# A change to a kernel

A Trainium2 kernel in raw Bass. Each change is traced through the code before it is run; then its result is given, and at the end why.

## The inputs

From the reference program:

~~~python
kernel_name = 'mk_vit_tower_cls_d1_tok_img768_r4_720362'
~~~

The reference program's inputs, by name, type and shape:

~~~text
x: float32 [16, 3, 96, 96]
cls_tok: float32 [1, 1, 192]
L0_tok_W_emb: float32 [768, 192]
L0_tok_b_emb: float32 [192]
L0_tok_pos_embedding: float32 [1, 37, 192]
L0_tok_cls_token: float32 [1, 1, 192]
L0_attn_qkv_w: float32 [576, 192]
L0_attn_out_w: float32 [192, 192]
L0_attn_anchor_q: float32 [1, 12, 192]
L0_attn_w_local: float32 []
L0_attn_w_stride: float32 []
L0_attn_w_global: float32 []
L0_ffn_Wg: float32 [192, 8]
L0_ffn_W1: float32 [8, 192, 768]
L0_ffn_b1: float32 [8, 768]
L0_ffn_W2: float32 [8, 768, 192]
L0_ffn_b2: float32 [8, 192]
~~~

## The kernel

This version passes the check below. Parts that the changes do not touch are left out, as marked.

~~~python
from contextlib import ExitStack
import numpy as np
import concourse.bass as bass
from concourse import mybir
F32 = mybir.dt.float32
F32R = mybir.dt.float32r
I32 = mybir.dt.int32
U32 = mybir.dt.uint32
ALU = mybir.AluOpType
ACT = mybir.ActivationFunctionType
AX = mybir.AxisListType
IMAGES = 16
CH, SIDE, PATCH = 3, 96, 16
GRID = SIDE // PATCH
D = 192
SEQ = GRID * GRID + 2
TOK = IMAGES * SEQ
PER = 3
GTOK = PER * SEQ
GROUPS = -(-IMAGES // PER)
# ... lines 21 to 27 left out
KV = 2 * PER * TW
# ... lines 29 to 31 left out
E, DF = 8, 768
FCH = DF // 128
TOP = 2
SLOTS = 128
REGION = -(-TOK // SLOTS)
EXTRA = (TOP * TOK - 1) // SLOTS
TILES = E + EXTRA
EMPTY = E * REGION
PASS = DF // 2
AHEAD = 4
WARM = 30
HEAD = 128
TAIL = D - HEAD
# ... lines 45 to 51 stand in the diff
NY = 3
SPREAD = 2
BLOCKS = -(-TOK // 128)
SPREAD_BANKS = (0, 1, 2, 3, 7)
EPS_LN = 1e-5
EPS_DEN = 1e-6
ROWS = IMAGES * GRID
def group(g):
    n = min(PER, IMAGES - PER * g)
    return g * GTOK, n * SEQ, n
CONSTS = {
    "ident": (128, 128),
    "band": (GTOK + 1, GTOK),
    "blk": (HALF, HALF),
    "ablk": (HA, HALF),
    "parity": (HALF, 2),
    "pair": (HALF, TW),
    "vmask": (GTOK, 2 * PER),
    "strided": (GTOK, GTOK),
    "tri": (GTOK, E * E),
# ... lines 72 to 78 stand in the diff
    "tile": (1, EXTRA * E),
}
OFF = {}
_at = 0
for _n, (_p, _c) in CONSTS.items():
    OFF[_n] = _at
    _at += _c
LOADED = _at
CONST_COLS = _at + TOK
def constants():
    c = np.zeros((128, CONST_COLS), np.float32)
    def put(name, a):
        p, n = CONSTS[name]
        c[:p, OFF[name]:OFF[name] + n] = a.reshape(p, n)
    put("ident", np.eye(128))
    j, s = np.arange(GTOK)[:, None], np.arange(GTOK)[None, :]
    same = j // SEQ == s // SEQ
    band = same & (j >= s - WIN // 2) & (j < s + WIN - WIN // 2)
    pos = np.arange(GTOK) % SEQ
    padded = np.maximum(0, WIN // 2 - pos) + np.maximum(0, pos + (WIN - WIN // 2) - SEQ)
    put("band", np.concatenate([band, padded[None]], 0))
    h = np.arange(HALF) // HD
    put("blk", h[:, None] == h[None, :])
    put("parity", h[:, None] % 2 == np.arange(2)[None, :])
    put("pair", h[:, None] % 2 == (np.arange(TW) // HD)[None, :])
    put("ablk", (np.arange(HA) // ANCH)[:, None] == h[None, :])
    img = (np.arange(GTOK) // SEQ)[:, None] == np.arange(PER)[None, :]
    strided = img & ((np.arange(GTOK) % SEQ % STRIDE) == 0)[:, None]
    put("vmask", np.stack([strided, img], 1))
    put("strided", same & ((np.arange(GTOK) % SEQ % STRIDE) == 0)[:, None])
    e = np.arange(E)
    put("tri", np.broadcast_to((e[:, None] > e[None, :])[None], (GTOK, E, E)))
# ... lines 111 to 118 stand in the diff
    put("tile", np.broadcast_to(np.arange(EXTRA)[:, None], (EXTRA, E)))
    c[:, LOADED:] = np.arange(TOK)
    return c
def build(nc, x, cls_tok, w_emb, b_emb, pos_emb, cls0, qkv_w, out_w, anchor_q, w_loc, w_str, w_glo,
          wg, w1, b1, w2, b2, consts, out):
    sent = nc.dram_tensor("sent", (EMPTY + 1, SLOTS, ROW), F32).ap()
    sums = [nc.dram_tensor(f"sums{i}", (TOK + SLOTS, D), F32).ap() for i in range(2)]
    halves = nc.dram_tensor("halves", (2, E, DF), F32).ap()
    with ExitStack() as ctx:
        def pool(stack):
            def sb(name, shape, dt=F32):
                return stack.enter_context(nc.sbuf_tensor(name, shape, dt))
            return sb
        def sem(name):
            return ctx.enter_context(nc.semaphore(name))
        psum = ctx.enter_context(nc.psum_tensor("ps", [128, 8, 512], F32))
        ps = [psum[:, i, :] for i in range(8)]
# ... lines 136 to 145 left out
        row = sb("row", [GTOK, GROUPS, TOP, ROW])
        blank = sb("blank", [SLOTS, ROW])
# ... lines 148 to 158 left out
        sel = sb("sel", [GTOK, GROUPS, TOP, E])
        both = sb("both", [GTOK, GROUPS, E])
        run = sb("run", [GTOK, GROUPS + 1, E])
        pick = sb("pick", [GTOK, TOP, E])
        index = sb("index", [GTOK, GROUPS, TOP], U32)
# ... lines 164 to 181 left out
        pairw = sb("pairw", [HALF, 2 * PER, TW])
# ... lines 183 to 188 left out
        xhT = sb("xhT", [HALF + 1, 2, TOK])
# ... lines 190 to 196 left out
        posa = sb("posa", [SEQ, D])
        posb = sb("posb", [SEQ, D])
        xT = sb("xT", [128, KCH, TOK])
# ... lines 200 to 204 left out
        vm = sb("vm", [GTOK, 2, 2, PAIRS, 2 * PER, TW])
        kT = sb("kT", [HALF, 3, 2, GTOK + PER])
# ... lines 207 to 211 left out
        kvb = sb("kvb", [HALF, 2, 2, 2 * PER, TW])
# ... lines 213 to 215 left out
        reca = sb("reca", [HA, 2, 2, PER])
# ... lines 217 to 222 left out
        cT = sb("cT", [E, TOK])
        first = sb("first", [128, GROUPS, D])
        counts = sb("counts", [1, E])
        full = sb("full", [1, E, REGION - 1])
        tiles = sb("tiles", [1, 4, E])
        ge = sb("ge", [1, 2, EXTRA, E])
        tabf = sb("tabf", [1, 2, EXTRA])
        tab = sb("tab", [1, 2, EXTRA], I32)
        xs = sb("xs", [SLOTS, NS, ROW])
        xhi = sb("xhi", [128, 2, 2, SLOTS], F32R)
        xlo = sb("xlo", [128, 2, SLOTS], F32R)
        xend = sb("xend", [END, 2, SLOTS], F32R)
        hid = sb("hid", [SLOTS, DF])
        hidT = sb("hidT", [128, FCH, SLOTS])
        ys = sb("ys", [SLOTS, NY, D])
        token = sb("token", [SLOTS, TOK])
        which = sb("which", [SLOTS, SPREAD])
        hot = sb("hot", [SLOTS, SPREAD, TOK])
# ... lines 241 to 243 left out
        def const(name):
            p, n = CONSTS[name]
            return cst[:p, OFF[name]:OFF[name] + n]
        ident = const("ident")
        blk = const("blk")
        ablk = const("ablk")
        parity = const("parity")
        band = const("band")
        vmask = const("vmask")
        tri = const("tri")
        strided = const("strided")
        before = const("before")
# ... lines 256 to 261 left out
        pos_in = sem("pos_in")
        anc_in = sem("anc_in")
        wv_in = sem("wv_in")
        wg_in = sem("wg_in")
        w1_in = sem("w1_in")
        b1_in = sem("b1_in")
        bias_out = sem("bias_out")
        bias_in = sem("bias_in")
        dup_in = [sem(f"dup_in{i}") for i in range(len(REPEATS))]
        w2_in = sem("w2_in")
# ... lines 272 to 278 stand in the diff
        last_in = [sem(f"last_in{i}") for i in range(2)]
        added = [sem(f"added{i}") for i in range(2)]
        xs_in = [sem(f"xs_in{i}") for i in range(NS)]
        out_done = sem("out_done")
        pe_patch_turned = sem("pe_patch_turned")
        pe_base = sem("pe_base")
        pe_weights_turned = sem("pe_weights_turned")
        pe_embedded = sem("pe_embedded")
        pe_xhat_turned = sem("pe_xhat_turned")
        pe_qk = sem("pe_qk")
# ... lines 289 to 300 left out
        pe_places = sem("pe_places")
# ... lines 302 to 330 left out
        dv_places = sem("dv_places")
# ... lines 332 to 335 left out
        dv_tab = sem("dv_tab")
# ... lines 337 to 354 left out
        ac_x2 = sem("ac_x2")
# ... lines 356 to 384 left out
        gp_row = sem("gp_row")
        block = ctx.enter_context(nc.Block())
        def patches_of(wh, k):
            return xT[:, k, :].rearrange("p (b s) -> p b s", s=SEQ)[:, :, 2:SEQ].rearrange(
# ... lines 389 to 393 left out
        def load_rows(engine, c, i):
            engine.dma_start(ximg[i * IMAGES:(i + 1) * IMAGES, c].rearrange("p y w -> p (y w)"),
                             x.rearrange("b c (i y) w -> c i b (y w)", y=PATCH)[c, i]).then_inc(x_in[c], 16)
        def turned(u):
            return ps[u % 4][:, 0:3 * ROWS].rearrange("p (w i b) -> p w i b", w=3, b=IMAGES)
# ... lines 399 to 402 left out
        def place_bank(g):
            return {DIRECT - 1: ps[2], GROUPS - 1: ps[7]}.get(g, ps[4])
# ... lines 405 to 414 left out
        def store_block(engine, b):
            n = min(128, TOK - 128 * b)
# ... lines 417 to 423 left out
        def _(sp):
# ... lines 425 to 433 left out
            sp.dma_start(posa[1:SEQ, :], pos_emb[0]).then_inc(pos_in, 16)
            sp.dma_start(posb[1:2, :], cls0.rearrange("a b d -> (a b) d")).then_inc(pos_in, 16)
            sp.dma_start(posb[2:SEQ, :], b_emb.partition_broadcast(SEQ - 2)).then_inc(pos_in, 16)
# ... lines 437 to 444 left out
            for e in range(0, E, 2):
                sp.dma_start(w1s[:, e:e + 2, 0], w1[e:e + 2, 0:HEAD].rearrange("e p f -> p e f")).then_inc(w1_in, 16)
                sp.dma_start(w1s[0:TAIL, e:e + 2, 1], w1[e:e + 2, HEAD:D].rearrange("e p f -> p e f")).then_inc(w1_in, 16)
            sp.wait_ge(gp_blank, 1)
            sp.dma_start(sent.rearrange("r p c -> p r c"),
                         blank[:].unsqueeze(1).broadcast_to([SLOTS, EMPTY + 1, ROW])).then_inc(sent_blank, 16)
            sp.dma_start(sums[1][TOK:], blank[:, 0:D]).then_inc(sums_in, 16)
            sp.dma_start(sums[0][0:128 * BLOCKS].rearrange("(b p) c -> p b c", p=128),
                         blank[:, 0:D].unsqueeze(1).broadcast_to([128, BLOCKS, D])).then_inc(sums_zero, 16)
            sp.dma_start(sums[0][128 * BLOCKS:], blank[0:TOK + SLOTS - 128 * BLOCKS, 0:D]).then_inc(sums_zero, 16)
# ... lines 455 to 461 left out
            sp.dma_start(halves[1], b1lo.bitcast(F32)).then_inc(bias_out, 16)
            sp.wait_ge(bias_out, 32)
            sp.dma_start(w1s[TAIL:TAIL + 1, :, 1, :], halves[0:1]).then_inc(bias_in, 16)
            sp.dma_start(w1s[BIAS_LO:END, :, 1, :], halves[1:2]).then_inc(bias_in, 16)
            attention_over(sp)
            sp.dma_start(token[:], consts[:, LOADED:]).then_inc(token_in, 16)
            def repeat_high(e):
                sp.wait_ge(ac_w1_high, e + 1)
                batch = [e in b for b in REPEATS].index(True)
                sp.dma_start(w1hi[TAIL:128, e, 1, :].bitcast(F32), w1hi[0:TAIL, e, 1, :].bitcast(F32)).then_inc(dup_in[batch], 16)
# ... lines 472 to 478 stand in the diff
                    source = sent[j * REGION]
                else:
                    place_of = sp.value_load(tab[0:1, 1, j - E:j - E + 1], min_val=0, max_val=EMPTY)
                    source = sent[bass.ds(place_of, 1)].rearrange("r p c -> (r p) c")
                sp.dma_start(xs[:, j % NS, :], source).then_inc(xs_in[j % NS], 16)
            for j in range(3):
                load_tile(j)
            for e in REPEATS[1]:
                repeat_high(e)
            for j in range(3, NS):
                load_tile(j)
            for g in range(GROUPS):
                t0, n, _ = group(g)
                sp.wait_ge(dv_first, g + 1)
                sp.dma_start(sums[1][t0:t0 + n, :], first[0:n, g, :]).then_inc(sums_in, 16)
            for e in range(AHEAD, E):
# ... lines 495 to 502 stand in the diff
            for j in (TILES - SPREAD - 2, TILES - SPREAD - 1):
                table = j % 2
                sp.wait_ge(added[table], scatters_done(j))
                sp.dma_start(before_last[table][:, 0:BLOCKS - 1],
                             sums[table][0:128 * (BLOCKS - 1)].rearrange("(b p) c -> p b c", p=128)).then_inc(last_in[table], 16)
                sp.dma_start(before_last[table][0:TOK - 128 * (BLOCKS - 1), BLOCKS - 1],
                             sums[table][128 * (BLOCKS - 1):TOK]).then_inc(last_in[table], 16)
            for b in range(0, BLOCKS, 2):
                store_block(sp, b)
            sp.wait_ge(out_done, 16 * BLOCKS)
        @block.tensor
        def _(pe):
            def hold_clock(bank, count):
                for _ in range(count):
                    pe.matmul(bank[:, 0:128], ones[:, 0:128], ones[:, 0:128], start=True, stop=True)
            pe.wait_ge(dv_one, 1)
            hold_clock(ps[4], WARM)
# ... lines 520 to 548 left out
            for k in range(KCH):
                turn_patches(k)
                if k == 1:
                    hold_clock(ps[4], 10)
                if k >= 2:
                    first_parts(k - 2)
                if k == 3:
                    hold_clock(ps[4], 4)
# ... lines 557 to 559 left out
            for k, part in enumerate((posa, posb)):
                last = pe.matmul(ps[5][0:GTOK, 0:D], const("repeat"), part[:], start=(k == 0), stop=(k == 1))
# ... lines 562 to 606 left out
            hold_clock(ps[1], 2)
            xhat_turn(0)
            hold_clock(ps[1], 2)
# ... lines 610 to 637 left out
            def outputs(g, i):
# ... lines 639 to 653 left out
                for kind in range(2):
                    for b in range(imgs):
                        cols = slice(b * SEQ, (b + 1) * SEQ)
                        for r in range(PAIRS):
                            rows = slice(TW * r, TW * (r + 1))
                            last = pe.matmul(ps[7][rows, i * GTOK + b * SEQ:i * GTOK + (b + 1) * SEQ],
                                             kvb[rows, g % 2, i, kind * PER + b, :], qx[rows, g % 2, kind, i, cols],
# ... lines 661 to 674 left out
            def turn_keys(g):
                t0, n, imgs = group(g)
                pe.wait_ge(ac_v, g + 1)
                for i in range(2):
                    keys = ktok[0:n, g % KS, i * HALF:(i + 1) * HALF]
                    c = i * (GTOK + PER)
                    pe.transpose(ps[3][0:HALF, c:c + n], keys, ident[0:n, 0:n])
                    last = pe.matmul(ps[3][0:HALF, c + n:c + n + imgs], keys, vmask[0:n, PER:PER + imgs], start=True, stop=True)
                last.then_inc(pe_keys_turned, 1)
            def turn_queries(g):
# ... lines 685 to 693 left out
                if g == 0:
                    pe.wait_ge(ac_keys_turned, 2)
                    hold_clock(ps[3], 3)
# ... lines 697 to 703 left out
            def through_anchors(g):
# ... lines 705 to 716 left out
                for i in range(2):
                    last = pe.matmul(ps[0][0:HA, 256 + i * PER:256 + i * PER + imgs], aq[:, i, :], kT[:, g % 3, i, n:n + imgs],
# ... lines 719 to 731 left out
            def scores(g, i):
                t0, n, _ = group(g)
                if i == 0:
# ... lines 735 to 738 left out
                    if g >= 4:
                        pe.wait_ge(dv_places, g - 3)
# ... lines 741 to 756 left out
            def x2_turn(g):
                t0, n, _ = group(g)
                pe.wait_ge(ac_x2, g + 1)
# ... lines 760 to 764 left out
                for i in range(2):
                    last = pe.transpose(x2_bank(g)[0:HALF, i * GTOK:i * GTOK + n],
                                        row[0:n, g, 0, i * HALF:(i + 1) * HALF], ident[0:n, 0:n])
# ... lines 768 to 775 left out
            def places(g):
# ... lines 777 to 782 left out
                else:
                    pe.wait_ge(dv_windows, 2 * min(g + 4, GROUPS))
                    if g >= 1:
                        pe.wait_ge(dv_places, g)
                pe.matmul(place_bank(g)[0:n, 0:E], before[0:n, 0:n], both[0:n, g, :], start=True, stop=False)
                pe.matmul(place_bank(g)[0:n, 0:E], ones[0:GTOK, 0:n], run[:, g, :], start=False, stop=True).then_inc(pe_places, 1)
# ... lines 789 to 798 left out
            def output_biases(gs):
# ... lines 800 to 802 left out
                pe.wait_ge(dv_places, GROUPS)
# ... lines 804 to 807 left out
            for t in range(GROUPS + 5):
                if t == 3:
                    pe.wait_ge(wg_in, 32)
                if GROUPS < t <= GROUPS + 2:
                    hold_clock(ps[3], 2)
# ... lines 813 to 815 left out
                if t == 2:
                    hold_clock(ps[5], 4)
# ... lines 818 to 822 left out
                if t == GROUPS + 2:
                    pe.wait_ge(ac_keys_turned, GROUPS)
                    hold_clock(ps[3], 4)
# ... lines 826 to 829 left out
                if t == GROUPS + 1:
                    hold_clock(ps[3], 2)
                if t == 3:
                    pe.wait_ge(ac_keys_turned, 3)
                    hold_clock(ps[3], 4)
# ... lines 835 to 844 left out
                if GROUPS <= t < GROUPS + 3:
                    hold_clock(ps[3], 2)
                if t == GROUPS + 3:
                    hold_clock(ps[3], 2)
                    pe.wait_ge(dv_h2, GROUPS - 1)
                    project_out(GROUPS - 1)
                    hold_clock(ps[3], 3)
                    x2_turn(GROUPS - 2)
                    hold_clock(ps[3], 1)
# ... lines 854 to 861 left out
                if t == GROUPS + 2:
                    hold_clock(ps[3], 4)
                if t == 3:
                    hold_clock(ps[3], 6)
# ... lines 866 to 869 left out
                if GROUPS <= t < GROUPS + 2:
                    hold_clock(ps[3], 2)
# ... lines 872 to 875 left out
                if t == GROUPS + 3:
                    hold_clock(ps[3], 3)
# ... lines 878 to 886 left out
            hold_clock(ps[3], 3)
# ... lines 888 to 891 left out
            pe.wait_ge(gp_own, 1)
            hold_clock(ps[3], 7)
            experts[0] = pe.value_load(own[0:1, 0:1], min_val=0, max_val=E - 1)
            turn_combine(range(4))
            hold_clock(ps[3], 7)
            experts[1] = pe.value_load(own[0:1, 1:2], min_val=0, max_val=E - 1)
            output_biases(range(2))
            hold_clock(ps[3], 3)
            output_biases(range(2, 4))
            hold_clock(ps[3], 2)
# ... lines 902 to 908 stand in the diff
            hold_clock(ps[3], 4)
            def turn_tokens(j):
                pe.wait_ge(xs_in[j % NS], 16 * (j // NS + 1))
                if j >= 2:
                    pe.wait_ge(dv_x_low, j - 1)
                pe.transpose(ps[j % 2][:, 0:SLOTS], xs[:, j % NS, 0:HEAD], ident)
                pe.transpose(ps[j % 2][:, SLOTS:2 * SLOTS],
                             xs[:, j % NS, HEAD:WIDE],
                             ident).then_inc(pe_tile_turned, 1)
            def of_expert(weights, expert):
                return weights[:, bass.ds(expert, 1)].rearrange("p e f -> p (e f)")
            def hidden(j, expert):
                pe.wait_ge(ac_x_high, j + 1)
                pe.wait_ge(dv_x_low, j + 1)
                for c in range(2):
# ... lines 924 to 931 left out
                    for n, (xx, ww) in enumerate(products):
# ... lines 933 to 955 left out
            def spread(j, blocks):
# ... lines 957 to 959 left out
                for b in blocks:
                    bank = SPREAD_BANKS[b]
                    n = min(128, TOK - 128 * b)
# ... lines 963 to 969 left out
            hold_clock(ps[3], 3)
            pe.wait_ge(bias_in, 32)
            for j in range(TILES + 1):
                if j < E:
                    pe.wait_ge(ac_w1_high, j + 1)
                    pe.wait_ge(dv_w1_low, j + 1)
                    for batch, repeated in enumerate(REPEATS):
# ... lines 977 to 980 left out
                elif j < TILES:
                    if j == E:
                        pe.wait_ge(dv_tab, 1)
                    experts[j] = pe.value_load(tab[0:1, 0, j - E:j - E + 1], min_val=0, max_val=E - 1)
# ... lines 985 to 1004 left out
        def _(ve):
            links = [0]
            def link(ins):
                links[0] += 1
                ins.then_inc(dv, 1)
                ve.wait_ge(dv, links[0])
            ve.memset(ones[:], 1.0).then_inc(dv_one, 1)
            ve.memset(posb[0:1, :], 0.0).then_inc(dv_posb_zero, 1)
            ve.memset(xT[:].rearrange("p k (b s) -> p k b s", s=SEQ)[:, :, :, 0:2], 0.0).then_inc(dv_class_zero, 1)
# ... lines 1014 to 1018 left out
            def anchor_features():
# ... lines 1020 to 1022 left out
                ve.scalar_tensor_tensor(anc[3][:], anc[0][:], 0.0, anc[2][:], ALU.max, ALU.add).then_inc(dv_anchors, 1)
# ... lines 1024 to 1031 left out
            def blend_from_largest():
                ve.wait_ge(wv_in, 48)
                link(ve.tensor_reduce(wv[:, 3:4], wv[:, 0:3], AX.X, ALU.max))
                ve.tensor_scalar(wvn[:, 0:3], wv[:, 0:3], wv[:, 3:4], None, ALU.subtract).then_inc(dv_band_diff, 1)
            def blend():
                ve.wait_ge(ac_band_exp, 1)
                link(ve.tensor_reduce(wv[:, 3:4], wv[:, 0:3], AX.X, ALU.add))
                link(ve.reciprocal(wvn[:, 3:4], wv[:, 3:4]))
                link(ve.tensor_scalar(wvn[:, 0:3], wv[:, 0:3], wvn[:, 3:4], None, ALU.mult))
            def blend_masks():
                ve.tensor_scalar(bandw[:], band[0:GTOK, :], wvn[:, 0:1], None, ALU.mult)
                for kind in range(2):
                    link(ve.tensor_scalar(pairw[:, kind * PER:(kind + 1) * PER, :],
                                          const("pair").unsqueeze(1).broadcast_to([HALF, PER, TW]),
                                          wvn[0:HALF, kind + 1:kind + 2], None, ALU.mult))
# ... lines 1047 to 1050 left out
            def embedded(g):
                n = group(g)[1]
                ve.wait_ge(pe_embedded, g + 1)
                ve.tensor_tensor(h[0:n, g, :], ps[6 + g % 2][0:n, 0:D], hbase[0:n, :], ALU.add).then_inc(dv_embedded, 1)
# ... lines 1055 to 1067 left out
            def scaled_queries(g):
                t0, n, _ = group(g)
                ve.tensor_tensor(prod[0:n, 2, :], qtok[0:n, g % KS, :], aqs[0:n, :], ALU.mult).then_inc(dv, 1)
                links[0] += 1
                ve.wait_ge(pe_key_sums, g + 1)
                ve.tensor_tensor(prod[0:n, 0:2, :], ps[4][0:n, 0:2 * D].rearrange("p (a c) -> p a c", a=2),
                                 qtok[0:n, g % KS, :].unsqueeze(1).broadcast_to([n, 2, D]), ALU.mult).then_inc(dv_key_sums, 1)
                ve.wait_ge(dv, links[0])
                ve.wait_ge(dv_key_sums, g + 1)
                link(ve.tensor_reduce(den[0:n], prod[0:n].rearrange("p a (h d) -> p a h d", d=HD), AX.X, ALU.add))
# ... lines 1078 to 1081 left out
                ve.tensor_tensor(qsc[0:n, g % 2].rearrange("p a (h d) -> p a h d", d=HD),
                                 qtok[0:n, g % KS, :].rearrange("p (h d) -> p h d", d=HD).unsqueeze(1).broadcast_to([n, 3, HEADS, HD]),
                                 den[0:n].unsqueeze(3).broadcast_to([n, 3, HEADS, HD]), ALU.mult).then_inc(dv_queries, 1)
            def over_anchors(g):
# ... lines 1086 to 1088 left out
                link(ve.tensor_scalar(r, ps[0][0:HA, 256:256 + 2 * PER].rearrange("p (i b) -> p i b", i=2)[:, :, 0:imgs],
# ... lines 1090 to 1093 left out
                ve.tensor_tensor(qas[:, g % 2, :, 0:n].rearrange("p i (b s) -> p i b s", s=SEQ),
                                 halves_of(ps[0][0:HA, 0:2 * GTOK], n).rearrange("p i (b s) -> p i b s", s=SEQ),
                                 r.unsqueeze(3).broadcast_to([HA, 2, imgs, SEQ]), ALU.mult).then_inc(dv_anchored, 1)
            def own_blocks(g):
# ... lines 1098 to 1100 left out
                ve.tensor_tensor(kvb[:, g % 2].rearrange("p i k c -> p i (k c)"),
                                 ps[5][0:HALF, 0:2 * KV].rearrange("p (i c) -> p i c", i=2),
                                 pairw[:].rearrange("p k c -> p (k c)").unsqueeze(1).broadcast_to([HALF, 2, KV]),
                                 ALU.mult).then_inc(dv_keys_values, 1)
            def windows(g, i):
                t0, n, _ = group(g)
                ve.wait_ge(pe_scores, 2 * g + i + 1)
                ve.tensor_tensor(at[0:n, g % 2, HH * i:HH * (i + 1), 0:n].rearrange("p (r a) s -> p r a s", a=2),
                                 psum[0:n, 4:7, 0:2 * n].rearrange("p r (a s) -> p r a s", a=2),
                                 bandw[0:n, 0:n].unsqueeze(1).unsqueeze(1).broadcast_to([n, PAIRS, 2, n]),
                                 ALU.mult).then_inc(dv_windows, 1)
            def residual(g):
                t0, n, _ = group(g)
                ve.wait_ge(pe_projected, g + 1)
                ve.tensor_tensor(h[0:n, g, :], ps[0][0:n, 0:D], h[0:n, g, :], ALU.add).then_inc(dv_h2, 1)
# ... lines 1116 to 1122 left out
            def take_places(g):
                n = group(g)[1]
                ve.wait_ge(pe_places, g + 1)
                ve.tensor_copy(slot[0:n, g, :], ps[4][0:n, 0:E]).then_inc(dv_places, 1)
                ve.wait_ge(dv_places, g + 1)
            def route(g, found):
# ... lines 1129 to 1137 left out
                link(ve.tensor_tensor(sel[0:n, g], topi[0:n, g, 0:TOP].unsqueeze(2).broadcast_to([n, TOP, E]),
                                      const("order")[0:n, :].unsqueeze(1).broadcast_to([n, TOP, E]), ALU.is_equal))
                ve.tensor_tensor(both[0:n, g, :], sel[0:n, g, 0, :], sel[0:n, g, 1, :], ALU.add).then_inc(dv_both, 1)
                ve.wait_ge(dv_both, 2 * g + 1)
                ve.tensor_tensor(run[:, g + 1, :], run[:, g, :], both[:, g, :], ALU.add).then_inc(dv_both, 1)
                ve.wait_ge(dv_both, 2 * g + 2)
            def route_kept(g):
                route(g, logit[0:group(g)[1], g, :])
            def route_direct(g):
                ve.wait_ge(pe_logits, g + 1)
                route(g, x2_bank(g)[0:group(g)[1], 256:256 + E])
            def shares(g):
                n = group(g)[1]
# ... lines 1151 to 1157 stand in the diff
                choose = ve.tensor_tensor(pick[0:n], sel[0:n, g], placed.unsqueeze(1).broadcast_to([n, TOP, E]), ALU.mult)
                if g >= DIRECT - 1:
                    choose.then_inc(dv_places, 1)
                    ve.wait_ge(dv_places, g + 1)
                else:
# ... lines 1163 to 1168 stand in the diff
                ve.wait_ge(pe_places, g + 1)
                send(g, place_bank(g)[0:group(g)[1], 0:E])
            def combine(g):
                n = group(g)[1]
                link(ve.tensor_scalar(part[0:n], sel[0:n, g, 0, :], row[0:n, g, 0, WIDE:WIDE + 1], None, ALU.mult))
                ve.scalar_tensor_tensor(comb[0:n, g, :], sel[0:n, g, 1, :], row[0:n, g, 1, WIDE:WIDE + 1], part[0:n],
                                        ALU.mult, ALU.add).then_inc(dv_combine, 1)
                ve.wait_ge(dv_combine, g + 1)
            ve.wait_ge(gp_route_zero, 3)
            ve.wait_ge(consts_in, 16)
            ve.wait_ge(gp_ktok_one, 1)
            patches_over(ve)
            for t in range(GROUPS + 5):
# ... lines 1182 to 1197 left out
                if t == GROUPS + 2:
                    shares(DIRECT - 1)
                    send_direct(DIRECT - 1)
# ... lines 1201 to 1208 left out
                if t == GROUPS + 3:
                    shares(DIRECT)
                    send_direct(DIRECT)
# ... lines 1212 to 1222 left out
                    combine(1)
                if t < GROUPS:
                    features(t)
                if 1 <= t < GROUPS - 3:
                    embedded(t + 3)
                if t == 0:
                    blend()
                    embedded(2)
                if t == 0:
                    embedded(3)
# ... lines 1233 to 1240 stand in the diff
            link(ve.tensor_scalar(xend[TAIL:BIAS_LO], ones[TAIL:BIAS_LO, 0:2].unsqueeze(2).broadcast_to([BIAS_LO - TAIL, 2, SLOTS]),
                                  0.0, None, ALU.mult))
            for r in (TAIL, BIAS_LO):
                link(ve.tensor_copy(xend[r:r + 1], ones[r:r + 1, 0:2].unsqueeze(2).broadcast_to([1, 2, SLOTS])))
            def weights_low(e):
                ve.wait_ge(ac_w1_high, e + 1)
                ve.tensor_tensor(w1lo[:, e, 0], w1s[:, e, 0], w1hi[:, e, 0].bitcast(F32), ALU.subtract)
                ve.tensor_tensor(w1lo[0:TAIL, e, 1], w1s[0:TAIL, e, 1], w1hi[0:TAIL, e, 1].bitcast(F32),
                                 ALU.subtract).then_inc(dv_w1_low, 1)
            ve.wait_ge(pe_counts, 1)
            ve.tensor_copy(counts[:], ps[0][0:1, 0:E]).then_inc(dv_count, 1)
            ve.wait_ge(dv_count, 1)
# ... lines 1253 to 1274 stand in the diff
                    ve.wait_ge(pe_hidden, 2 * (j - 1))
                ve.tensor_tensor(xlo[:, j % 2, :], ps[j % 2][:, 0:SLOTS], xhi[:, j % 2, 0].bitcast(F32), ALU.subtract)
                ve.tensor_tensor(xhi[TAIL:128, j % 2, 1, :], ps[j % 2][TAIL:128, SLOTS:2 * SLOTS],
                                 xhi[TAIL:128, j % 2, 1].bitcast(F32), ALU.subtract).then_inc(dv_x_low, 1)
            def one_hot(j):
                s = j - (TILES - SPREAD)
                if s == 0:
                    ve.wait_ge(token_in, 16)
                ve.wait_ge(pe_tile_turned, j + 1)
                link(ve.tensor_copy(which[:, s:s + 1], xs[:, j % NS, WIDE + 1:].bitcast(U32)))
# ... lines 1285 to 1287 left out
            for g in range(GROUPS):
                t0, n, _ = group(g)
                ve.wait_ge(pe_out_bias, 2 * (g // 2) + 2)
                ve.tensor_tensor(first[0:n, g, :], ps[(6, 7, 4)[g // 2]][0:n, (g % 2) * 256:(g % 2) * 256 + D],
                                 h[0:n, g, :], ALU.add).then_inc(dv_first, 1)
            for j in range(TILES):
                ve.wait_ge(pe_hidden, 2 * j + 2)
                if j >= 1:
                    ve.wait_ge(pe_hidden_turned, 2 * j)
                ve.tensor_scalar(hid[:, PASS:DF], ps[3][:, 0:PASS], 0.0, None, ALU.max).then_inc(dv_hidden, 1)
                if j + 2 < TILES:
                    tokens_low(j + 2)
                ve.wait_ge(pe_hidden_turned, 2 * j + 2)
                if j >= 1:
                    ve.wait_ge(pe_answers, j)
# ... lines 1303 to 1308 stand in the diff
            ve.wait_ge(last_in[1], 32)
            ve.tensor_tensor(both_tables[:, 0:BLOCKS - 1], before_last[0][:, 0:BLOCKS - 1], before_last[1][:, 0:BLOCKS - 1],
                             ALU.add).then_inc(dv_tables, 1)
            n = TOK - 128 * (BLOCKS - 1)
            ve.tensor_tensor(both_tables[0:n, BLOCKS - 1], before_last[0][0:n, BLOCKS - 1], before_last[1][0:n, BLOCKS - 1],
                             ALU.add).then_inc(dv_tables, 1)
            ve.wait_ge(dv_tables, 2)
            for b, bank in enumerate(SPREAD_BANKS):
                n = min(128, TOK - 128 * b)
                ve.wait_ge(pe_spread, b + 1)
                ve.tensor_tensor(final[0:n, b, :], ps[bank][0:n, 0:D], both_tables[0:n, b, :], ALU.add).then_inc(dv_final, 1)
        @block.scalar
        def _(ac):
# ... lines 1322 to 1341 left out
            def root(g, layer):
# ... lines 1343 to 1353 left out
                dst, done = (xn[0:n, g, :], ac_xhat) if layer == 0 else (row[0:n, g, 0, 0:D], ac_x2)
# ... lines 1355 to 1418 left out
            def combine_out(c):
                lo, hi = 4 * c * GTOK, (4 * GTOK, TOK)[c]
                ac.wait_ge(pe_combine_turned, c + 1)
                ac.activation(cT[:, lo:hi], ps[5][0:E, 0:hi - lo], ACT.Copy).then_inc(ac_combine_turned, 1)
            def weights_high(e):
                ac.activation(w1hi[:, e, 0], w1s[:, e, 0], ACT.Copy)
                ac.activation(w1hi[0:TAIL, e, 1], w1s[0:TAIL, e, 1], ACT.Copy).then_inc(ac_w1_high, 1)
            for t in range(GROUPS + 5):
                if 0 <= t - 1 < GROUPS:
# ... lines 1428 to 1431 left out
                    ac.activation(kT[:, (t - 1) % 3, :, 0:n + imgs],
                                  ps[3][0:HALF, 0:2 * (GTOK + PER)].rearrange("p (i t) -> p i t", i=2)[:, :, 0:n + imgs], ACT.Copy).then_inc(ac_keys_turned, 1)
# ... lines 1434 to 1443 left out
                if t == GROUPS + 3:
# ... lines 1445 to 1452 left out
                    weights_high(0)
# ... lines 1454 to 1485 left out
                if t >= GROUPS + 3:
                    weights_high(t - GROUPS - 2)
            combine_out(0)
            weights_high(3)
            combine_out(1)
            weights_high(4)
            def tokens_high(j):
                ac.wait_ge(pe_tile_turned, j + 1)
                if j >= 2:
                    ac.wait_ge(pe_hidden, 2 * (j - 1))
                ac.activation(xhi[:, j % 2], ps[j % 2][:, 0:2 * SLOTS].rearrange("p (i t) -> p i t", i=2), ACT.Copy)
                ac.activation(xend[0:TAIL, j % 2, :], ps[j % 2][0:TAIL, SLOTS:2 * SLOTS], ACT.Copy).then_inc(ac_x_high, 1)
            def weigh(j):
                ac.wait_ge(pe_answers, j + 1)
                if j >= NY:
# ... lines 1501 to 1507 stand in the diff
                ac.wait_ge(pe_hidden, 2 * j + 1)
                if j >= 1:
                    ac.wait_ge(pe_hidden_turned, 2 * j - 1)
                ac.activation(hid[:, 0:PASS], ps[2][:, 0:PASS], ACT.Relu).then_inc(ac_hidden, 1)
                if j >= 1:
# ... lines 1513 to 1520 stand in the diff
                ac.activation(hidT[:, 0:3, :].rearrange("p k t -> p (k t)"), ps[4][:, 0:PASS], ACT.Copy).then_inc(ac_hidden_turned, 1)
            weigh(TILES - 1)
            for b in range(1, BLOCKS, 2):
                store_block(ac, b)
        @block.gpsimd
        def _(po):
            linked = {}
            for k, w in enumerate((w_loc, w_str, w_glo)):
                po.dma_start(wv[:, k:k + 1], w.partition_broadcast(GTOK)).then_inc(wv_in, 16)
            for i in range(2):
                po.dma_start(anc[0][:, i, :], anchor_q.rearrange("o a (b d) -> (o a b) d", d=HD)[i * HA:(i + 1) * HA, :]).then_inc(anc_in, 16)
            def link(ins, signal=gp):
                linked[id(signal)] = linked.get(id(signal), 0) + 1
                ins.then_inc(signal, 1)
                po.wait_ge(signal, linked[id(signal)])
            po.wait_ge(dv_anchors, 2)
            po.wait_ge(consts_in, 16)
            for i in range(2):
                link(po.tensor_tensor(aqT[:, i], anc[3][:, i, :].unsqueeze(1).broadcast_to([HA, HH, HD]),
                                      ablk.rearrange("p (a d) -> p a d", d=HD), ALU.mult), gp_anchors)
            link(po.memset(qktok[96:GTOK + 1], 1.0), gp_ktok_one)
            link(po.memset(blank[:, 0:WIDE + 1], 0.0))
            link(po.tensor_copy(blank[:, WIDE + 1:ROW].bitcast(U32), const("number")[:, GROUPS:GROUPS + 1]), gp_blank)
            link(po.tensor_copy(own[:], const("expert")), gp_own)
# ... lines 1545 to 1550 stand in the diff
            po.wait_ge(b1_in, 32)
            link(po.tensor_copy(b1hi, b1s[:]), gp_bias_split)
            link(po.tensor_tensor(b1lo, b1s[:], b1hi.bitcast(F32), ALU.subtract), gp_bias_split)
            def copy_row(g):
                n = group(g)[1]
# ... lines 1556 to 1561 stand in the diff
                for k in range(TOP):
# ... lines 1563 to 1569 stand in the diff
                if g >= 4:
                    copy_row(g - 4)
                po.wait_ge(ac_v, g + 1)
                if g >= 2:
                    po.wait_ge(pe_keys_values, g - 1)
                for i in range(2):
                    v = vtok[0:n, g % 3, i * HALF:(i + 1) * HALF].rearrange("p (r c) -> p r c", c=TW)
                    link(po.tensor_tensor(vm[0:n, g % 2, i], v.unsqueeze(2).broadcast_to([n, PAIRS, 2 * PER, TW]),
                                          vmask[0:n, :].unsqueeze(1).unsqueeze(3).broadcast_to([n, PAIRS, 2 * PER, TW]),
                                          ALU.mult), gp_masked_values)
                if g == 0:
                    turning_over(po)
                    embedding_over(po)
                    link(po.memset(vexp[:], 0.0), gp_vexp_zero)
                if g >= 2:
                    po.wait_ge(pe_heads, g - 1)
                for a in range(2):
                    link(po.tensor_copy(
                        vexp[0:n, g % 2].rearrange("p (r a) c -> p r a c", a=2)[:, :, a, a * HD:(a + 1) * HD],
                        vtok[0:n, g % 3].rearrange("p (r c) -> p r c", c=TW)[:, :, a * HD:(a + 1) * HD]), gp_head_values)
            po.wait_ge(sent_blank, 16)
            copy_row(2)
            scatter(0)
            copy_row(3)
            scatter(1)
# ... lines 1595 to 1603 stand in the diff
                if j == 1:
                    po.wait_ge(sums_in, 16 * (GROUPS + 1))
                if j >= 2:
                    po.wait_ge(added[j % 2], scatters_done(j - 2))
                po.indirect_dma_start(sums[j % 2], bass.IndirectOffsetOnAxis(ap=xs[:, j % NS, WIDE + 1:].bitcast(U32), axis=0),
                                      ys[:, j % NY, :], None, compute_op=ALU.add).then_inc(added[j % 2], 16)
            po.wait_ge(added[(TILES - SPREAD - 2) % 2], scatters_done(TILES - SPREAD - 2))
            po.wait_ge(added[(TILES - SPREAD - 1) % 2], scatters_done(TILES - SPREAD - 1))
_INS = ["x", "cls_tok", "L0_tok_W_emb", "L0_tok_b_emb", "L0_tok_pos_embedding", "L0_tok_cls_token",
        "L0_attn_qkv_w", "L0_attn_out_w", "L0_attn_anchor_q", "L0_attn_w_local", "L0_attn_w_stride",
        "L0_attn_w_global", "L0_ffn_Wg", "L0_ffn_W1", "L0_ffn_b1", "L0_ffn_W2", "L0_ffn_b2"]
def kernel(**inputs):
# ... lines 1616 to 1619 left out
    for name in _INS:
        a = np.ascontiguousarray(inputs[name])
# ... lines 1622 to 1625 left out
    args.append(nc.dram_tensor("out", (IMAGES, SEQ, D), F32, kind="ExternalOutput").ap())
# ... lines 1627 to 1629 left out
~~~

## The check

Each version is built for the chip and then run in the instruction-level simulator with its race detector on. The run must end, and the outputs must be finite and agree with the reference within bounds. A version can fail by a data race, a semaphore race, a deadlock, NaN or inf, wrong values, a read of memory that it has not written, or a refusal by the build. The simulator fills memory that was never written with NaN and refuses most reads of bytes that still belong to an earlier tile. The race detector takes semaphore waits and drains, with what follows from them, as order. Queue order serves between TensorE's matmuls and transposes, except in the row-tile case below; on another engine it does not order a compute instruction's write after an earlier compute instruction's read, whatever the distance. It also counts as data races, when nothing orders them, two engines on one PSUM bank and 32-partition quadrant, reads included; two matmuls from different row tiles of one tiling mode into one bank and quadrant; and two Pool instructions in which different Q7 cores both read or both write the same 16 partitions, the cores being counted from each operand's start partition. A wait on an engine's compute instruction covers its earlier compute instructions. Most reads of SBUF or PSUM bytes last written under another tensor's name are refused, padding included.

## Change 1, to the kernel above

~~~diff
--- before.py
+++ after.py
@@ -45,7 +45,10 @@
 WIDE = D + TAIL
 ROW = WIDE + 2
 DIRECT = GROUPS - 3
-REPEATS = ((0, 1, 2), (3, 4, 5), (6, 7))
+REPEATS = ((0, 1, 2), (3, 4), (5, 6, 7))
+LAST = GROUPS - 1
+SECOND = 64
+SENT_LAST = SECOND + (IMAGES - PER * LAST) * SEQ
 BIAS_LO = 96
 END = BIAS_LO + 1
 NS = 6
@@ -72,7 +75,7 @@
     "order": (GTOK, E),
     "before": (GTOK, GTOK),
     "region": (1, E),
-    "number": (128, GROUPS + 1),
+    "number": (128, GROUPS + 2),
     "repeat": (SEQ, GTOK),
     "expert": (1, E),
     "full": (1, E * (REGION - 1)),
@@ -111,8 +114,10 @@
     put("order", np.broadcast_to(e, (GTOK, E)))
     put("before", j < s)
     put("region", e * REGION * SLOTS)
-    put("number", np.concatenate([np.arange(128)[:, None] + np.arange(GROUPS) * GTOK,
-                                  np.arange(128)[:, None] + TOK], 1))
+    p = np.arange(128)
+    twice = np.where(p < group(LAST)[1], p + LAST * GTOK, np.where((p >= SECOND) & (p < SENT_LAST), p - SECOND + LAST * GTOK, p + TOK))
+    put("number", np.concatenate([p[:, None] + np.arange(LAST) * GTOK, twice[:, None], p[:, None] + TOK,
+                                  p[:, None] + EMPTY * SLOTS], 1))
     put("repeat", np.arange(SEQ)[:, None] == (np.arange(GTOK) % SEQ)[None, :])
     put("expert", e)
     put("full", e[:, None] * REGION * SLOTS + np.arange(1, REGION)[None, :] * SLOTS)
@@ -272,7 +277,9 @@
         w2_late = sem("w2_late")
         sent_blank = sem("sent_blank")
         sent_in = sem("sent_in")
-        sent_late = [sem(f"sent_late{i}") for i in range(4)]
+        sent_late = [sem(f"sent_late{i}") for i in range(3)]
+        dv_last_row = sem("dv_last_row")
+        gp_last_blank = sem("gp_last_blank")
         sums_in = sem("sums_in")
         sums_zero = sem("sums_zero")
         token_in = sem("token_in")
@@ -472,7 +479,7 @@
             for e in REPEATS[0]:
                 repeat_high(e)
             sp.wait_ge(sent_in, 16 * TOP * (GROUPS - 2))
-            for i in range(4):
+            for i in range(3):
                 sp.wait_ge(sent_late[i], 16)
             def load_tile(j):
                 if j < E:
@@ -495,8 +502,9 @@
                 load_w2(e)
             for e in REPEATS[2]:
                 repeat_high(e)
-            sp.wait_ge(dv_tab, 1)
             for j in range(NS, TILES):
+                if j == E:
+                    sp.wait_ge(dv_tab, 1)
                 sp.wait_ge(pe_tile_turned, j - NS + 1)
                 sp.wait_ge(added[(j - NS) % 2], scatters_done(j - NS))
                 load_tile(j)
@@ -902,7 +910,7 @@
             turn_combine(range(4, GROUPS))
             hold_clock(ps[3], 4)
             output_biases((4,))
-            hold_clock(ps[3], 3)
+            hold_clock(ps[3], 2)
             output_biases((5,))
             hold_clock(ps[3], 2)
             pe.wait_ge(sent_late[-1], 16)
@@ -1151,7 +1159,8 @@
                 ve.wait_ge(ac_weight_exp, g + 1)
                 link(ve.tensor_scalar(share[0:n, g, 1:2], share[0:n, g, 0:1], 1.0, None, ALU.add))
                 link(ve.reciprocal(row[0:n, g, 0, WIDE:WIDE + 1], share[0:n, g, 1:2]))
-                ve.wait_ge(gp_row, g + 1)
+                if g < LAST:
+                    ve.wait_ge(gp_row, g + 1)
                 link(ve.tensor_tensor(row[0:n, g, 1, WIDE:WIDE + 1], row[0:n, g, 0, WIDE:WIDE + 1], share[0:n, g, 0:1], ALU.mult))
             def send(g, placed):
                 n = group(g)[1]
@@ -1163,6 +1172,21 @@
                     link(choose)
                 with nc.allow_low_precision(reason="row numbers: whole, one term of each sum is not zero"):
                     ve.tensor_reduce(index[0:n, g, :], pick[0:n], AX.X, ALU.add).then_inc(dv_row, 1)
+            def copy_last():
+                n = group(LAST)[1]
+                ve.wait_ge(ac_x2, LAST + 1)
+                ve.tensor_copy(row[0:n, LAST, 0, D:WIDE], row[0:n, LAST, 0, HEAD:D]).then_inc(dv_last_row, 1)
+                ve.tensor_copy(row[SECOND:SENT_LAST, LAST, 0, 0:D], row[0:n, LAST, 0, 0:D]).then_inc(dv_last_row, 1)
+                ve.tensor_copy(row[SECOND:SENT_LAST, LAST, 0, D:WIDE], row[0:n, LAST, 0, HEAD:D]).then_inc(dv_last_row, 1)
+            def send_last(placed):
+                n = group(LAST)[1]
+                ve.tensor_copy(row[SECOND:SENT_LAST, LAST, 0, WIDE:WIDE + 1], row[0:n, LAST, 1, WIDE:WIDE + 1]).then_inc(dv_last_row, 1)
+                ve.wait_ge(pe_places, LAST + 1)
+                ve.tensor_tensor(pick[0:n], sel[0:n, LAST], placed.unsqueeze(1).broadcast_to([n, TOP, E]), ALU.mult).then_inc(dv_places, 1)
+                ve.wait_ge(dv_places, LAST + 1)
+                with nc.allow_low_precision(reason="row numbers: whole, one term of each sum is not zero"):
+                    for k, r in enumerate((0, SECOND)):
+                        ve.tensor_reduce(index[r:r + n, LAST, 0:1], pick[0:n, k:k + 1], AX.X, ALU.add).then_inc(dv_last_row, 1)
             def send_kept(g):
                 send(g, slot[0:group(g)[1], g, :])
             def send_direct(g):
@@ -1233,8 +1257,9 @@
             shares(GROUPS - 2)
             send_direct(GROUPS - 2)
             route_direct(GROUPS - 1)
+            copy_last()
             shares(GROUPS - 1)
-            send_direct(GROUPS - 1)
+            send_last(place_bank(LAST)[0:group(LAST)[1], 0:E])
             for g in range(DIRECT - 1, GROUPS):
                 combine(g)
             attention_over(ve)
@@ -1253,22 +1278,25 @@
             weights_low(0)
             weights_low(1)
             count, start, end, rest = (tiles[:, k, :] for k in range(4))
-            link(ve.tensor_tensor(full[:], counts[:].unsqueeze(2).broadcast_to([1, E, REGION - 1]),
-                                  const("full").rearrange("p (e r) -> p e r", e=E), ALU.is_gt))
-            link(ve.tensor_reduce(count, full[:], AX.X, ALU.add))
-            link(ve.tensor_tensor(ge[:, 0, 0:E, :], count.unsqueeze(1).broadcast_to([1, E, E]),
-                                  tri[0:1].rearrange("p (a b) -> p a b", a=E), ALU.mult))
-            link(ve.tensor_reduce(start, ge[:, 0, 0:E, :], AX.X, ALU.add))
-            link(ve.tensor_tensor(end, start, count, ALU.add))
-            link(ve.tensor_scalar(rest, count, -1.0, float(REGION), ALU.mult, ALU.add))
             number = const("tile").rearrange("p (j e) -> p j e", e=E)
-            link(ve.tensor_tensor(ge[:, 0], number, end.unsqueeze(1).broadcast_to([1, EXTRA, E]), ALU.is_ge))
-            link(ve.tensor_tensor(ge[:, 1], ge[:, 0], rest.unsqueeze(1).broadcast_to([1, EXTRA, E]), ALU.mult))
-            link(ve.tensor_reduce(tabf[:], ge[:], AX.X, ALU.add))
-            link(ve.tensor_tensor(tabf[:, 1, :], tabf[:, 1, :], number[:, :, 0], ALU.add))
-            link(ve.tensor_scalar(tabf[:, 0, :], tabf[:, 0, :], float(E - 1), None, ALU.min))
-            link(ve.tensor_scalar(tabf[:, 1, :], tabf[:, 1, :], 1.0, float(EMPTY), ALU.add, ALU.min))
-            ve.tensor_copy(tab[:], tabf[:]).then_inc(dv_tab, 1)
+            def full_tiles():
+                link(ve.tensor_tensor(full[:], counts[:].unsqueeze(2).broadcast_to([1, E, REGION - 1]),
+                                      const("full").rearrange("p (e r) -> p e r", e=E), ALU.is_gt))
+                link(ve.tensor_reduce(count, full[:], AX.X, ALU.add))
+                link(ve.tensor_tensor(ge[:, 0, 0:E, :], count.unsqueeze(1).broadcast_to([1, E, E]),
+                                      tri[0:1].rearrange("p (a b) -> p a b", a=E), ALU.mult))
+                link(ve.tensor_reduce(start, ge[:, 0, 0:E, :], AX.X, ALU.add))
+            def ends_passed():
+                link(ve.tensor_tensor(end, start, count, ALU.add))
+                link(ve.tensor_scalar(rest, count, -1.0, float(REGION), ALU.mult, ALU.add))
+                link(ve.tensor_tensor(ge[:, 0], number, end.unsqueeze(1).broadcast_to([1, EXTRA, E]), ALU.is_ge))
+            def experts_and_places():
+                link(ve.tensor_tensor(ge[:, 1], ge[:, 0], rest.unsqueeze(1).broadcast_to([1, EXTRA, E]), ALU.mult))
+                link(ve.tensor_reduce(tabf[:], ge[:], AX.X, ALU.add))
+                link(ve.tensor_tensor(tabf[:, 1, :], tabf[:, 1, :], number[:, :, 0], ALU.add))
+                link(ve.tensor_scalar(tabf[:, 0, :], tabf[:, 0, :], float(E - 1), None, ALU.min))
+                link(ve.tensor_scalar(tabf[:, 1, :], tabf[:, 1, :], 1.0, float(EMPTY), ALU.add, ALU.min))
+                ve.tensor_copy(tab[:], tabf[:]).then_inc(dv_tab, 1)
             def tokens_low(j):
                 ve.wait_ge(ac_x_high, j + 1)
                 if j >= 2:
@@ -1303,6 +1331,12 @@
                 ve.tensor_copy(hidT[:, 3:6, :].rearrange("p k t -> p (k t)"), ps[5][:, 0:PASS]).then_inc(dv_hidden_turned, 1)
                 if j + 2 < E:
                     weights_low(j + 2)
+                if j == 2:
+                    full_tiles()
+                if j == 3:
+                    ends_passed()
+                if j == 4:
+                    experts_and_places()
                 if TILES - SPREAD <= j + 1 < TILES:
                     one_hot(j + 1)
             ve.wait_ge(last_in[0], 32)
@@ -1501,7 +1535,6 @@
                     ac.wait_ge(added[(j - NY) % 2], scatters_done(j - NY))
                 ac.activation(ys[:, j % NY, :], ps[6 + j % 2][:, 0:D], ACT.Copy,
                               scale=xs[:, j % NS, WIDE:WIDE + 1]).then_inc(ac_answers, 1)
-            weights_high(5)
             tokens_high(0)
             tokens_high(1)
             for j in range(TILES):
@@ -1513,8 +1546,8 @@
                     weigh(j - 1)
                 if j + 2 < TILES:
                     tokens_high(j + 2)
-                if j + 6 < E:
-                    weights_high(j + 6)
+                if j + 5 < E:
+                    weights_high(j + 5)
                 ac.wait_ge(pe_hidden_turned, 2 * j + 1)
                 if j >= 1:
                     ac.wait_ge(pe_answers, j)
@@ -1545,6 +1578,8 @@
             for g in range(GROUPS):
                 link(po.tensor_copy(row[:, g, :, WIDE + 1].bitcast(U32),
                                     const("number")[0:GTOK, g:g + 1].broadcast_to([GTOK, TOP])))
+            link(po.memset(row[:, LAST, 0, 0:WIDE + 1], 0.0), gp_last_blank)
+            link(po.tensor_copy(index[:, LAST, 0:1], const("number")[0:GTOK, GROUPS + 1:GROUPS + 2]), gp_last_blank)
             link(po.memset(both[:], 0.0), gp_route_zero)
             link(po.memset(run[:, 0, :], 0.0), gp_route_zero)
             link(po.tensor_copy(run[0:1, 0, :], const("region")), gp_route_zero)
@@ -1556,6 +1591,11 @@
                 po.wait_ge(ac_x2, g + 1)
                 link(po.tensor_copy(row[0:n, g, :, D:WIDE], row[0:n, g, 0, HEAD:D].unsqueeze(1).broadcast_to([n, TOP, TAIL])))
                 link(po.tensor_copy(row[0:n, g, 1, 0:D], row[0:n, g, 0, 0:D]), gp_row)
+            def scatter_last():
+                po.wait_ge(dv_last_row, 6)
+                po.indirect_dma_start(sent.rearrange("r p c -> (r p) c"),
+                                      bass.IndirectOffsetOnAxis(ap=index[0:SENT_LAST, LAST, 0:1], axis=0),
+                                      row[0:SENT_LAST, LAST, 0, :], None).then_inc(sent_late[TOP], 16)
             def scatter(g):
                 n = group(g)[1]
                 po.wait_ge(dv_row, g + 1)
@@ -1563,7 +1603,7 @@
                     po.indirect_dma_start(sent.rearrange("r p c -> (r p) c"),
                                           bass.IndirectOffsetOnAxis(ap=index[0:n, g, k:k + 1], axis=0),
                                           row[0:n, g, k, :],
-                                          None).then_inc(sent_in if g < GROUPS - 2 else sent_late[TOP * (g - GROUPS + 2) + k], 16)
+                                          None).then_inc(sent_in if g < GROUPS - 2 else sent_late[k], 16)
             patches_over(po)
             for g in range(GROUPS):
                 t0, n, imgs = group(g)
@@ -1595,9 +1635,8 @@
             scatter(2)
             copy_row(4)
             scatter(3)
-            copy_row(5)
             scatter(4)
-            scatter(5)
+            scatter_last()
             po.wait_ge(sums_zero, 32)
             for j in range(TILES - SPREAD):
                 po.wait_ge(ac_answers, j + 1)
~~~

### Trace

1. The diff in order.
 - REPEATS becomes (0,1,2),(3,4),(5,6,7). LAST=5, SECOND=64, and SENT_LAST=64+1*38=102.
 - "number" goes from 7 to 8 columns, and its column 5 carries the last group's tokens twice.
 - sent_late shrinks to 3 semaphores. dv_last_row and gp_last_blank are new.
 - SP waits on three sent_late semaphores and takes dv_tab only at j == E.
 - One PE hold_clock loses a matmul.
 - shares skips gp_row for LAST. copy_last and send_last run on DVE in place of the last send.
 - The tile-table arithmetic moves into DVE iterations j=2,3,4.
 - ACT weights_high(5) moves into iteration 0.
 - Pool blanks row[:, 5, 0, 0:257] and fills index[:, 5, 0]. copy_row(5) and scatter(5) give way to scatter_last.

2. Constants. TOK=608, GTOK=114, GROUPS=6, EMPTY=40, WIDE=256, ROW=258. The concatenation is 5+1+1+1=8 columns, matching (128, GROUPS+2). Column 5 holds 570+p for p 0..37, 570+p-64 for p 64..101, and p+608 otherwise. Column 6 is p+608, and `blank` still takes `GROUPS:GROUPS+1`, so its token numbers are unchanged. Column 7 is p+5120. `sent` has 41*128=5248 rows, so 5120+113 is in bounds. The SBUF growth is one fp32 column.

3. Do the new Pool writes race with later writers? The memset of row and the copy into index are both linked, so Pool waits for each before going on to `link(po.memset(both[:], 0.0), gp_route_zero)`. DVE takes `ve.wait_ge(gp_route_zero, 3)` ahead of its group loop, which places both blanks before every DVE write of row or index. ACT writes row[0:38,5,0,0:D] at ac_x2=6, after DVE's residual for that group through the h data flow. The exact ACT wait lies in omitted lines, but its input is produced by DVE after that wait. The memset stops at column 256, so the token number in column 257 survives.

4. copy_last. `ve.wait_ge(ac_x2, LAST + 1)` covers the ACT data.
 - The first copy reads columns 128:192 and writes 192:256, with no overlap.
 - The second reads partitions 0..37, columns 0:192, and writes partitions 64..101.
 - The third reads 128:192 of the low partitions and writes 192:256 of the high ones.
 None reads or writes what another writes, so no self-wait is needed among them. Is the partition shift legal? Start partitions are 0 and 64, both quadrant starts, and 64+38=102 fits in 114 rows. The Trainium skill's model of VectorE holding tracks input and output start quadrants separately. Each copy has one input, so none of them can be the earlier instruction of the two-input quadrant hang, the one whose two SBUF inputs start in different quadrants. PE only reads row columns 0:192 in x2_turn, which copy_last leaves alone on partitions 0..37.

5. shares(5). The reciprocal writes row[0:38,5,0,256] and is linked, and the product into row[0:38,5,1,256] is linked too. The skipped gp_row wait would need 6, while Pool now raises gp_row only five times (copy_row 0..4), so the skip matches. No Pool copy touches group 5's payload any more. combine(5) reads only the two WIDE cells, both written. Row k=1, columns 0:256, is unwritten for group 5 and no printed line reads it.

6. send_last. The copy to row[64:102,5,0,256] reads a linked value. pick is rewritten after group 4's reduce read it. Same-engine write after read needs a wait, and the links in route_direct(5) and shares(5) follow that reduce, which covers it. The multiply reads place_bank(5)=ps[7] after `ve.wait_ge(pe_places, LAST + 1)`. It raises dv_places to 6, as the old direct form did, so `pe.wait_ge(dv_places, GROUPS)` still opens and guards reuse of ps[7]. The reduces wait for dv_places 6 and take pick[0:38,0:1] into index[0:38,5,0:1] and pick[0:38,1:2] into index[64:102,5,0:1]; the shapes agree. Low precision is allowed around them.

7. Does dv_last_row reach 6? Three in copy_last, one share copy, two reduces: six, all from DVE. `po.wait_ge(dv_last_row, 6)` therefore cannot pass early. It also covers the earlier reciprocal and, through DVE's own wait, ACT's x2 write.

8. scatter_last reads partitions 0..101, all 258 columns. Partitions 0..37 hold choice 0 and 64..101 choice 1. Partitions 38..63 hold zeros with token p+608 and index 5120+p. That is byte for byte what the blank region already holds at those rows, so empty tiles are unaffected. All destinations in the DMA are distinct, since a token's two experts own different regions, the places within a region count both choices of the earlier tokens, and the filler rows go to 5120+p, which meets the skill's rule on unique indirect-DMA destinations. The blanking DMA finished earlier (`po.wait_ge(sent_blank, 16)`).

9. Semaphore counts for sent. scatter(0..3) gives sent_in 128, and SP waits for 16*2*4=128. scatter(4) raises sent_late[0] and [1]; scatter_last raises sent_late[2]. SP waits on all three and PE's sent_late[-1] is the third. Each has one DMA, so no mixed fill of a count is possible.

10. Pool against DVE for a cycle: shares(4) needs gp_row 5 from copy_row(4), which follows scatter(2), needing dv_row 3. DVE reaches send 2 before shares(4). scatter(4) needs dv_row 5, given before copy_last. There is no cycle. Omitted lines could hold another dv_row wait; none is printed.

11. ACT weights. Order is 0,1,2,3,4 before the token loop, then 5,6,7 at j=0,1,2. SP's REPEATS[1] needs ac_w1_high 5, which exists before tile work, so tiles 3..5 load freely. REPEATS[2] needs 8, raised at ACT j=2 after tokens_high(4), which needs tile 4, already loaded by SP. Expert 5 is the first user of batch 2. PE's exact dup_in wait is not printed, but it iterates over REPEATS. DVE weights_low(5) at j=3 needs count 6, available from ACT j=0.

12. Table move. DVE at j=4 runs tokens_low(6) before experts_and_places, so tile 6 must load before dv_tab. Would an SP wait block it? The wait now sits at j == 8, after tiles 6 and 7, so no cycle forms. Tile 6 reuses xs slot 0 after pe_tile_turned 1 and added[0] for tile 0, which follow all readers of that slot. PE reads tab at j=8 after dv_tab, needing only DVE iteration 4 and work PE has already issued.

13. Table data order: start, count, end, rest, ge and tabf each pass through link, and the three functions are called in dependence order. Slice ge[:,0] is rewritten only after the linked reduce that read it. The closure names count, start, end, rest and number are not rebound in the printed DVE code. tab is written once.

14. The shorter hold_clock changes no data. The riskiest new access is scatter_last's 102-row read across blanked, shared and shifted partitions; `po.wait_ge(dv_last_row, 6)` closes it together with Pool's own links. No fault remains in the printed lines. The forecast is a pass, with the small residue in unprinted waits.

Verdict before the run: it passes the check (chance of passing: 87 in 100).

### Result

The version passed the check.

## Why change 1 passed

A near version deadlocked:

~~~text
DeadlockException: Deadlock detected!
simulate(): machine quiescent with 5 timeline(s) still parked — deadlock:
  Core 0: PE waits for SP, SP waits for DVE, DVE waits for ACT, ACT waits for PE.
  Core 0: PE is stuck at I-1929 (EventSemaphore, just before kernel.py:921): xs_in0 (Sem135) is 16 and must be >= 32. SP I-150 (DMACopy, kernel.py:490) would add 16, but comes 1 instruction after I-149, where SP is stuck; 1 more instruction would add to it.
  Core 0: SP is stuck at I-149 (EventSemaphore, just before kernel.py:490): dv_tab (Sem195) is 0 and must be >= 1. DVE I-3975 (TensorCopy, kernel.py:1298) would add 1, but comes 12 instructions after I-3956, where DVE is stuck.
[cut]
~~~

From that version to this one:

~~~diff
--- before.py
+++ after.py
@@ -116,5 +116,5 @@
     put("region", e * REGION * SLOTS)
     p = np.arange(128)
-    twice = np.where(p < group(LAST)[1], p, np.where((p >= SECOND) & (p < SENT_LAST), p - SECOND, p + GTOK)) + LAST * GTOK
+    twice = np.where(p < group(LAST)[1], p + LAST * GTOK, np.where((p >= SECOND) & (p < SENT_LAST), p - SECOND + LAST * GTOK, p + TOK))
     put("number", np.concatenate([p[:, None] + np.arange(LAST) * GTOK, twice[:, None], p[:, None] + TOK,
                                   p[:, None] + EMPTY * SLOTS], 1))
@@ -503,6 +503,7 @@
             for e in REPEATS[2]:
                 repeat_high(e)
-            sp.wait_ge(dv_tab, 1)
             for j in range(NS, TILES):
+                if j == E:
+                    sp.wait_ge(dv_tab, 1)
                 sp.wait_ge(pe_tile_turned, j - NS + 1)
                 sp.wait_ge(added[(j - NS) % 2], scatters_done(j - NS))
~~~

The easiest place to break is the tile table's move into the expert loop. DVE now writes `tab` in its iteration j=4, after `tokens_low(j + 2)`, that is after tile 6 has been handled. Tile 6 therefore has to be loaded without the table. The guard `if j == E:` before `sp.wait_ge(dv_tab, 1)` ensures this: SP loads tiles 6 and 7 first, and `tab` is read only from j=8 on.

The near version waited for `dv_tab` before `for j in range(NS, TILES)`. The message shows the result. PE needs `xs_in0` at 32, the second load of slot 0, which is tile 6. SP is stuck one instruction before that DMACopy, with `dv_tab` at 0. DVE is stuck 12 instructions before the TensorCopy that raises it; the code makes its wait likely the one on `ac_x_high` for tile 6 in `tokens_low(6)`. ACT's `tokens_high(6)` waits for `pe_tile_turned` 7, hence for PE. The ring is closed.

The rule comes from the code and the message: each queue blocks in order at its wait, so a wait must not stand before work that its own producer needs. In this version, tile 6 asks only for `pe_tile_turned` 1 and the finished scatter of tile 0. Neither depends on the table.

The trace in hindsight. The forecast was right. Step 12 decided it: it found that iteration 4 takes tile 6 before the table and that the SP wait comes after tiles 6 and 7. Step 14 ranked the combined scatter as riskiest, and its count of six on `dv_last_row` (3+1+2) holds. Step 3 rested partly on ACT's unprinted wait, step 10 on the left-out DVE schedule, and step 11 on PE's unprinted `dup_in` wait. The pass settles these doubts for the simulator run; nothing was run on a chip.

To carry over. When a producer's work is moved later into a pipelined loop, list what its queue must pass first, prefetch of later tiles included, and check that no engine waits for the result before supplying that prefetch.
